# A change to a kernel

A Trainium2 kernel in Tile for eight cores. Each change is traced through the code before it is run; then its result is given, and at the end why.

## The inputs

From the reference program:

~~~python
kernel_name = 'mk_prb_d1_jaxref_r4_e89807'
_drawn_inputs = setup_float32
def setup_float32(seed: int=0):
    np.random.seed(seed)
    _w = jnp.asarray
    def _L0_attn_setup():
        import jax, jax.numpy as jnp
        import numpy as np
        B, T, D, H, R = (1, 1024, 256, 16, 64)
        HD = D // H
        STD = 0.02
        def _low_rank_proj(x, a, b):
            mid = jnp.einsum('btd,hdr->bhtr', x, a)
            return jnp.einsum('bhtr,hrd->bhtd', mid, b)
        key = jax.random.key(0)
        ks = jax.random.split(key, 8)
        return {'hidden_states': jax.random.normal(ks[0], (B, T, D), jnp.float32), 'q_a': STD * jax.random.normal(ks[1], (H, D, R), jnp.float32), 'q_b': STD * jax.random.normal(ks[2], (H, R, HD), jnp.float32), 'k_a': STD * jax.random.normal(ks[3], (H, D, R), jnp.float32), 'k_b': STD * jax.random.normal(ks[4], (H, R, HD), jnp.float32), 'v_w': STD * jax.random.normal(ks[5], (D, D), jnp.float32), 'v_b': jnp.zeros((D,), jnp.float32), 'o_w': STD * jax.random.normal(ks[6], (D, D), jnp.float32), 'o_b': jnp.zeros((D,), jnp.float32)}
    _L0_attn_in = _L0_attn_setup()
    def _L0_ffn_setup():
        import jax, jax.numpy as jnp
        import numpy as np
        N_EXPERT_CAPACITY = 2
        key = jax.random.key(0)
        k1, k2, k3, k4 = jax.random.split(key, 4)
        B, S, D, E, F = (8, 256, 256, 8, 512)
        x = jax.random.normal(k1, (B, S, D), dtype=jnp.float32)
        choice_w = jax.random.uniform(k2, (E, D), dtype=jnp.float32, minval=-1.0, maxval=1.0) * (1.0 / np.sqrt(D))
        w1 = jax.random.uniform(k3, (E, D, F), dtype=jnp.float32, minval=-1.0, maxval=1.0) * (1.0 / np.sqrt(D))
        w2 = jax.random.uniform(k4, (E, F, D), dtype=jnp.float32, minval=-1.0, maxval=1.0) * (1.0 / np.sqrt(F))
        return {'x': x, 'choice_w': choice_w, 'w1': w1, 'w2': w2}
    _L0_ffn_in = _L0_ffn_setup()
    _d = {'L0_attn_hidden_states': _L0_attn_in['hidden_states'], 'L0_attn_q_a': _L0_attn_in['q_a'], 'L0_attn_q_b': _L0_attn_in['q_b'], 'L0_attn_k_a': _L0_attn_in['k_a'], 'L0_attn_k_b': _L0_attn_in['k_b'], 'L0_attn_v_w': _L0_attn_in['v_w'], 'L0_attn_v_b': _L0_attn_in['v_b'], 'L0_attn_o_w': _L0_attn_in['o_w'], 'L0_attn_o_b': _L0_attn_in['o_b'], 'L0_ffn_choice_w': _L0_ffn_in['choice_w'], 'L0_ffn_w1': _L0_ffn_in['w1'], 'L0_ffn_w2': _L0_ffn_in['w2']}
    _x0 = _d['L0_attn_hidden_states']
    _d['L0_attn_hidden_states'] = jax.random.normal(jax.random.fold_in(jax.random.key(0), 1), (16, 512, 256), dtype=_x0.dtype)
    del _x0
    return _d
def setup_float32(seed=0):
    import zlib
    import numpy as np
    out = dict(_drawn_inputs(seed))
    spreads = {'L0_attn_v_b': (0.0, 0.292), 'L0_attn_o_b': (0.0, 0.1)}
    factors = {'L0_attn_q_a': 8.0,
     'L0_attn_q_b': 8.0,
     'L0_attn_k_a': 8.0,
     'L0_attn_k_b': 8.0,
     'L0_attn_v_w': 4.8}
    for name, (base, spread) in spreads.items():
        noise = np.random.default_rng([zlib.crc32(name.encode()), seed]).standard_normal(out[name].shape)
        drawn = base * np.exp(spread * noise) if base else spread * noise
        out[name] = jnp.asarray(drawn.astype(out[name].dtype))
    for name, factor in factors.items():
        out[name] = (out[name] * factor).astype(out[name].dtype)
    return out
def setup_inputs():
    return {k: jnp.asarray(v).astype(jnp.bfloat16) for k, v in setup_float32(0).items()}
~~~

## The kernel

This version passes the check below. Parts that the changes do not touch are left out, as marked.

~~~python
# ... lines 1 to 3 stand in the diff
from concourse.masks import make_identity
F32 = mybir.dt.float32
BF = mybir.dt.bfloat16
I32 = mybir.dt.int32
ACT = mybir.ActivationFunctionType
ALU = mybir.AluOpType
AX = mybir.AxisListType
CORES = ("core_a", "core_b", "hbm")
SHIFT = 26.0
def input_shard_spec():
    return {"L0_attn_hidden_states": (CORES, None, None)}
def kernel(tc, ins, outs):
    nc = tc.nc
    V, A, G, PE, SY = nc.vector, nc.scalar, nc.gpsimd, nc.tensor, nc.sync
    x = ins["L0_attn_hidden_states"]
    out = outs[0]
    NB = 2
    with (
        tc.sbuf_pool(name="cst", bufs=1) as cst,
        tc.sbuf_pool(name="wrk", bufs=2) as wrk,
        tc.sbuf_pool(name="ptp", bufs=20) as ptp,
        tc.psum_pool(name="psc", bufs=2) as psc,
        tc.psum_pool(name="psm", bufs=2) as psm,
        tc.psum_pool(name="psy", bufs=1) as psy,
        tc.tile_pool(name="drm", bufs=1, space=bass.MemoryType.DRAM) as drm,
    ):
        def sb(shape, dt, name):
            return cst.tile(shape, dt, name=name)
        early_cm = tc.sbuf_pool(name="early", bufs=1)
        early = early_cm.__enter__()
        def eb(shape, dt, name):
            return early.tile(shape, dt, name=name)
        def mps(shape, dt, name="mps"):
            return psm.tile(shape, dt, name=name, tag="mps")
        x_sb = sb([128, 8, 256], BF, "x_sb")
        qa = eb([128, 32, 64], BF, "qa")
        ka = eb([128, 32, 64], BF, "ka")
        qb = eb([128, 16, 16], BF, "qb")
        kb = eb([128, 16, 16], BF, "kb")
        vw = eb([128, 2, 256], BF, "vw")
        ow = sb([128, 2, 256], BF, "ow")
        cw = eb([8, 256], BF, "cw")
        vb = sb([128, 2], BF, "vb")
        ob = sb([128, 256], BF, "ob")
        w1 = sb([128, 8, 2, 512], BF, "w1")
        w2 = sb([128, 8, 4, 256], BF, "w2")
        xv = x[:, :, :].rearrange("b (t p) d -> p (b t) d", p=128)
        kav = ins["L0_attn_k_a"][:, :, :].flatten().rearrange("(p j r) -> p j r", p=128, j=32)
        qav = ins["L0_attn_q_a"][:, :, :].flatten().rearrange("(p j r) -> p j r", p=128, j=32)
        SY.dma_start(out=x_sb[:, 0:4], in_=xv[:, 0:4])
        SY.dma_start(out=ka[0:64], in_=kav[0:64])
        SY.dma_start(out=qa[0:64], in_=qav[0:64])
        SY.dma_start(out=x_sb[:, 4:8], in_=xv[:, 4:8])
        for (t_, n_) in ((kb, "L0_attn_k_b"), (qb, "L0_attn_q_b")):
            src = ins[n_][:, :, :].rearrange("h r e -> r h e")
            for hh in range(2):
                SY.dma_start(out=t_[64 * hh : 64 * hh + 64], in_=src)
        SY.dma_start(out=cw[:], in_=ins["L0_ffn_choice_w"][:, :])
        SY.dma_start(out=ka[64:128], in_=kav[64:128])
        SY.dma_start(out=qa[64:128], in_=qav[64:128])
        SY.dma_start(out=vw[:], in_=ins["L0_attn_v_w"][:, :].rearrange("(a p) i -> p a i", p=128))
        SY.dma_start(out=ow[:], in_=ins["L0_attn_o_w"][:, :].rearrange("(a p) i -> p a i", p=128))
        with nc.allow_non_contiguous_dma(reason="512-byte bias vector"):
            SY.dma_start(out=vb[:], in_=ins["L0_attn_v_b"][:].rearrange("(a p) -> p a", p=128))
        SY.dma_start(out=ob[:], in_=ins["L0_attn_o_b"][:].partition_broadcast(128))
        for e in range(8):
            SY.dma_start(out=w1[:, e], in_=ins["L0_ffn_w1"][e].rearrange("(p h) f -> p h f", h=2))
        SY.dma_start(out=w2[:, 0:4], in_=ins["L0_ffn_w2"][0:4].rearrange("e (a p) d -> p e a d", p=128))
        SY.dma_start(out=w2[:, 4:8], in_=ins["L0_ffn_w2"][4:8].rearrange("e (a p) d -> p e a d", p=128))
        ident = sb([128, 128], BF, "ident")
        make_identity(nc, ident[:])
        ip_i = sb([128, 1], I32, "ip_i")
        G.iota(ip_i[:], pattern=[[0, 1]], base=0, channel_multiplier=1)
        tmp_i = sb([128, 1], I32, "tmp_i")
        maskO = sb([128, 1], F32, "maskO")
        maskE = sb([128, 1], F32, "maskE")
        shb = sb([128, 1], F32, "shb")
        G.memset(shb[:], -SHIFT)
        warm = sb([128, 1], F32, "warm")
        A.activation(warm[:], shb[:], ACT.Exp)
        vpad = sb([128, NB * 4, 16, 32], BF, "vpad")
        V.memset(vpad[:], 0.0)
        identf = sb([128, 128], F32, "identf")
        make_identity(nc, identf[:])
        ones = sb([128, 128], BF, "ones")
        G.memset(ones[:], 1.0)
        onespad = sb([128, 4, 32], BF, "onespad")
        G.memset(onespad[:], 0.0)
        for i in range(4):
            G.memset(onespad[:, i, 8 * i : 8 * i + 8], 1.0)
        iota_p = sb([128, 1], F32, "iota_p")
        row_i = eb([128, 128], I32, "row_i")
        G.iota(row_i[:], pattern=[[1, 128]], base=1, channel_multiplier=0)
        iota_row = sb([128, 128], BF, "iota_row")
        tmp_i2 = sb([128, 1], I32, "tmp_i2")
        c1 = sb([128, 1], F32, "c1")
        bd_i = eb([128, 128], I32, "bd_i")
        G.iota(bd_i[:], pattern=[[1, 128]], base=128, channel_multiplier=-1)
        bd_i2 = eb([128, 128], I32, "bd_i2")
        bd = sb([128, 128], BF, "bd")
        st = sb([128, 8, 6], F32, "st")
        mv = sb([128, 8, 2], F32, "mv")
        rstd = sb([128, 8], F32, "rstd")
        xn = sb([128, 8, 256], BF, "xn")
# ... lines 108 to 110 left out
        def stats(i):
            V.bn_stats(st[:, i], x_sb[:, i])
            V.bn_aggr(mv[:, i], st[:, i])
        def newton(b):
            bs = slice(4 * b, 4 * b + 4)
            V.tensor_scalar(va[:, bs], mv[:, bs, 1], 1e-5, None, ALU.add)
            yield
            V.tensor_scalar(si[:, bs], va[:, bs].bitcast(I32), 1, None, ALU.logical_shift_right)
            yield
            V.tensor_scalar(rstd[:, bs].bitcast(I32), si[:, bs], -1.0, float(0x5F3759DF), ALU.mult, ALU.add)
            yield
            for _ in range(3):
                V.tensor_tensor(sq[:, bs], rstd[:, bs], rstd[:, bs], ALU.mult)
                yield
                V.scalar_tensor_tensor(sq[:, bs], sq[:, bs], -0.5, va[:, bs], ALU.mult, ALU.mult)
                yield
                V.scalar_tensor_tensor(rstd[:, bs], sq[:, bs], 1.5, rstd[:, bs], ALU.add, ALU.mult)
                yield
        def dsl(ap2, H):
            return ap2.rearrange("p (m h) -> p h m", h=2)[:, H]
        xT = eb([128, 2, 1024], BF, "xT")
        xnT = sb([128, 2, 1024], BF, "xnT")
        def xpose(src, dst, b, e0, e1):
            tp = mps([128, 2, 512], BF)
            for i in range(4):
                for H in range(2):
                    PE.transpose(tp[:, H, 128 * i : 128 * i + 128], dsl(src[:, b * 4 + i], H), ident[:])
            sl = slice(512 * b, 512 * b + 512)
            if e0 is e1 is A:
                A.copy(dst[:, :, sl], tp[:])
            else:
                for H, e in enumerate((e0, e1)):
                    if e is A:
                        A.copy(dst[:, H, sl], tp[:, H])
                    else:
                        V.tensor_copy(dst[:, H, sl], tp[:, H])
        WT = {}
        aTs = {}
        def w_xpose(nm, g):
            a_ = ka if nm == "k" else qa
            ps = slice(64 * g, 64 * g + 64)
            tp = psc.tile([128, 16, 64], BF, name="tp", tag="sc")
            aT = eb([128, 64, 16], BF, f"aT{nm}{g}")
            for jh in range(2):
                for jj in range(8 * jh, 8 * jh + 8):
                    PE.transpose(tp[:, jj], a_[ps, 2 * jj : 2 * jj + 2, :].rearrange("p a r -> p (a r)"), ident[ps, ps])
                A.copy(aT[:, :, 8 * jh : 8 * jh + 8], tp[:, 8 * jh : 8 * jh + 8].rearrange("p j d -> p d j"))
            aTs[nm, g] = aT
        def w_fold(nm, g, tags, eng):
            b_ = kb if nm == "k" else qb
            aT = aTs[nm, g]
            for H in range(2):
                wp = psy.tile([128, 128], F32, name="wp", tag=tags[H]) if tags else mps([128, 128], F32)
                for h in range(8):
                    PE.matmul(
                        wp[:, 16 * h : 16 * h + 16],
                        lhsT=aT[64 * H : 64 * H + 64, 8 * h : 8 * h + 8, :].rearrange("r d j -> r (d j)"),
                        rhs=b_[64 * H : 64 * H + 64, 8 * g + h, :],
                        start=True, stop=True,
                    )
                w_ = sb([128, 128], BF, f"W{nm}{g}{H}")
                if eng is A:
                    A.copy(w_[:], wp[:])
                else:
                    V.tensor_copy(w_[:], wp[:])
                WT[nm, g, H] = w_
        qT = sb([128, 2, 1024], BF, "qT")
        kE = sb([128, 2, 1024], BF, "kE")
        kO = sb([128, 2, 1024], BF, "kO")
        def proj_qk(b, g, qeng=None):
            for nm in ("k", "q"):
                pp = mps([128, 512], F32)
                for H in range(2):
                    PE.matmul(pp[:], lhsT=WT[nm, g, H][:], rhs=xnT[:, H, 512 * b : 512 * b + 512], start=(H == 0), stop=(H == 1))
                sl = slice(512 * b, 512 * b + 512)
                if nm == "q":
                    if qeng is A:
                        A.copy(qT[:, g, sl], pp[:])
                    else:
                        V.tensor_copy(qT[:, g, sl], pp[:])
                else:
                    kt = wrk.tile([128, 512], BF, name="kt")
                    A.copy(kt[:], pp[:])
                    V.tensor_scalar(kE[:, g, sl], kt[:], maskE[:], None, ALU.mult)
                    V.tensor_scalar(kO[:, g, sl], kt[:], maskO[:], None, ALU.mult)
        vT = sb([128, 2, 256], BF, "vT")
        def proj_v(b):
            for s2 in range(2):
                pp = mps([128, 2, 256], F32)
                for s in range(2):
                    t = b * 4 + s2 * 2 + s
                    for H in range(2):
                        PE.matmul(pp[:, s], lhsT=xnT[:, H, 128 * t : 128 * t + 128], rhs=vT[:, H], start=(H == 0), stop=(H == 1))
                t0 = b * 4 + s2 * 2
                src = pp[:].rearrange("p s (hp par e) -> p (s hp) par e", par=2, e=16)
# ... lines 206 to 213 stand in the diff
            for i in range(4):
                stats(i)
            xpose(x_sb, xT, 0, A, A)
            w_xpose("k", 0)
            n0 = newton(0)
            for _ in range(3):
                next(n0)
            V.tensor_scalar(tmp_i[:], ip_i[:], 16, None, ALU.bitwise_and)
            next(n0)
            V.tensor_scalar(maskO[:], tmp_i[:], 16.0, None, ALU.is_equal)
            next(n0)
            V.tensor_scalar(maskE[:], tmp_i[:], 0.0, None, ALU.is_equal)
            next(n0)
            V.tensor_scalar(tmp_i2[:], ip_i[:], 4, None, ALU.logical_shift_right)
            next(n0)
            V.tensor_scalar(c1[:], tmp_i2[:], 1.0, None, ALU.add)
            next(n0)
            V.tensor_scalar(bd_i2[:], bd_i[:], 15, None, ALU.bitwise_and)
            next(n0)
            V.tensor_scalar(bd[:], bd_i2[:], 0.0, None, ALU.is_equal)
            for _ in n0:
                pass
            w_xpose("q", 0)
            w_fold("k", 0, "YL", A)
            for i in range(4):
                V.tensor_scalar(xn[:, i], x_sb[:, i], mv[:, i, 0:1], rstd[:, i : i + 1], ALU.subtract, ALU.mult)
            xpose(x_sb, xT, 1, A, A)
            w_fold("q", 0, "YL", A)
            stats(4)
            stats(5)
            xpose(xn, xnT, 0, A, V)
            stats(6)
            stats(7)
            tpc = lps([128, 2, 8], BF)
            for H in range(2):
                PE.transpose(tpc[:, H], dsl(cw[:], H), ident[0:8, 0:8])
            V.tensor_copy(cwT[:], tpc[:])
            proj_qk(0, 0, A)
            rp = lps([128, 9, 8], F32)
            for H in range(2):
                PE.matmul(rp[:, 8], lhsT=ones[:], rhs=cwT[:, H], start=(H == 0), stop=(H == 1))
            for i in range(8):
                for H in range(2):
                    PE.matmul(rp[:, i], lhsT=xT[:, H, 128 * i : 128 * i + 128], rhs=cwT[:, H], start=(H == 0), stop=(H == 1))
            for _ in newton(1):
                pass
        yu = sb([128, 2, NB, 512], BF, "yu")
# ... lines 261 to 307 stand in the diff
                            h = g * 8 + 2 * r + par
                            first = j == 0 and par == 0 and (not isL or g == 0)
                            last = j == 3 and par == 1 and (not isL or g == 1)
                            PE.matmul(
                                dst[32 * r : 32 * r + 32, 128 * j : 512],
                                lhsT=onespad[:, 2 * g + par] if isL else vpad[:, b * 4 + j, h],
# ... lines 314 to 324 stand in the diff
            rl = wrk.tile([128, 4, 16], F32, name="rl")
            V.reciprocal(rl[:], ltp[:].rearrange("p t (c k) -> p t c k", k=8)[:, :, :, 0])
# ... lines 327 to 431 stand in the diff
                    oh[:, t],
                    iota_row[:, None, :].to_broadcast([128, 8, 128]),
# ... lines 434 to 501 stand in the diff
        y = lb([128, 8, 2, 256], BF, "y")
        outv = out[:, :, :].rearrange("(r b) (t p) d -> b t p r d", b=2, p=128)
        with tc.collective(replica_groups=[list(range(8))], shared_outs=[w1[:], qT[:], kE[:], kO[:], xnT[:]], sems=8) as cc:
            for b in range(NB):
                for eh in range(2):
                    yp = psc.tile([128, 4, 256], F32, name="yp", tag="sc")
                    for e4 in range(4):
                        e = eh * 4 + e4
                        for f in range(4):
                            PE.matmul(yp[:, e4], lhsT=hTs[e][:, f, 128 * b : 128 * b + 128], rhs=w2[:, e, f], start=(f == 0), stop=(f == 3))
                    for e4 in range(4):
                        e = eh * 4 + e4
                        g_ = gsb[:, b * 8 + e : b * 8 + e + 1]
                        A.activation(y[:, e, b], yp[:, e4], ACT.Copy, scale=g_)
                for t in range(4):
                    i = b * 4 + t
                    op = mps([128, 256], F32)
                    PE.matmul(op[:], lhsT=ident[:], rhs=x_sb[:, i], start=True, stop=False)
                    for g in range(2):
                        PE.matmul(op[:], lhsT=yT[:, g, b, 128 * t : 128 * t + 128], rhs=owT[:, g], start=False, stop=False)
                    for e in range(8):
                        PE.matmul(op[:], lhsT=ohT[:, b * 8 + e, 128 * t : 128 * t + 128], rhs=y[:, e, b], start=False, stop=(e == 7))
                    V.tensor_tensor(mine[i][:], op[:], bias[:], ALU.add)
                    inc = cc.remote_dma_broadcast_einops(every[i], mine[i][:], remote_sem=cc.sems[i], repeat="R p f -> S p R f")
                    cc.wait_inc(cc.sems[i], inc, acquire=[every[i]])
                    SY.dma_start(out=outv[b, t], in_=every[i])
        late_cm.__exit__(None, None, None)
~~~

## The check

Each version is built for the chip and then run in the instruction-level simulator with its race detector on. The run must end, and the outputs must be finite and agree with the reference within bounds. A version can fail by a data race, a semaphore race, a deadlock, NaN or inf, wrong values, a read of memory that it has not written, or a refusal by the build. The simulator fills memory that was never written with NaN and refuses most reads of bytes that still belong to an earlier tile. Tile gives a tile its slot at its first write; tiles of one tag take their slots in the order in which the code first writes them, while other ready work may be reordered; a deadlock over slots is found when the kernel is built.

## Change 1, to the kernel above

~~~diff
--- before.py
+++ after.py
@@ -1,3 +1,4 @@
+from itertools import chain
 import concourse.bass as bass
 import concourse.tile as tile
 from concourse import mybir
@@ -206,8 +207,7 @@
                 dst = vpad[:, t0 : t0 + 2].rearrange("p s (hp par) w -> p (s hp) (par w)", par=2)
                 for par in range(2):
                     V.tensor_copy(dst[:, :, par * 48 : par * 48 + 16], src[:, :, par])
-        def lps(shape, dt):
-            return psy.tile(shape, dt, name="lps", tag="L")
+        lps = mps
         cwT = sb([128, 2, 8], BF, "cwT")
         sew = sb([128, 8], F32, "sew")
         with tc.manual_schedule(engines={mybir.EngineType.PE, mybir.EngineType.Activation, mybir.EngineType.DVE}):
@@ -261,47 +261,56 @@
         yT = sb([128, 2, NB, 512], BF, "yT")
         pts = {}
         Ls = {}
-        def quad(b, g, qd):
+        us = {}
+        late_cm = tc.sbuf_pool(name="late", bufs=1, reuse_waits="tile")
+        def lb(shape, dt, name):
+            return late.tile(shape, dt, name=name)
+        units = [(b, g, qd, kind) for b in range(NB) for g in range(2) for qd in range(2) for kind in range(5)]
+        def score(i):
+            b, g, qd, kind = units[i]
             rr = (2 * qd, 2 * qd + 1)
-            for kind in range(5):
-                u = psc.tile([128, 2, 512], F32, name="u", tag="sc")
-                pt = ptp.tile([128, 2, 512], BF, name="pt")
-                if kind < 2:
-                    items = [(0, kind, 0)]
-                elif kind < 4:
-                    items = [(0, kind - 2, 1), (384, kind - 2, 3)]
-                else:
-                    items = [(0, 0, 2), (256, 1, 2)]
-                for c0, par, j in items:
-                    kk = kE if par == 0 else kO
-                    n = 512 - 128 * j
-                    for bank in range(2):
-                        r = rr[bank]
-                        PE.matmul(
-                            u[:, bank, c0 : c0 + n],
-                            lhsT=kk[32 * r : 32 * r + 32, g, 512 * b + 128 * j : 512 * b + 128 * j + 128],
-                            rhs=qT[32 * r : 32 * r + 32, g, 512 * b + 128 * j : 512 * b + 512],
-                            start=True, stop=True, skip_group_check=True,
-                        )
-                        pts[b, g, r, par, j] = (pt, bank, c0)
-                A.activation(pt[:], u[:], ACT.Exp, bias=shb[:], scale=0.25)
-                if kind < 2:
-                    aps = [(pt[:, :, 0:128], [[0, 2], [1, 128]])]
-                elif kind < 4:
-                    aps = [(pt[:, :, 0:128], [[0, 2], [1, 128]]), (pt[:, :, 384:512], [[0, 2], [1, 128]])]
-                else:
-                    blk = pt[:].rearrange("p a (c t) -> p a c t", c=2)[:, :, :, 0:128]
-                    aps = [(blk, [[0, 2], [0, 2], [1, 128]])]
-                for blk, pat in aps:
-                    G.affine_select(out=blk, in_=blk, pattern=pat, compare_op=ALU.is_ge, fill=0.0, base=0, channel_multiplier=-1)
+            u = psc.tile([128, 2, 512], F32, name="u", tag="sc")
+            pt = ptp.tile([128, 2, 512], BF, name="pt")
+            us[i] = u, pt
+            if kind < 2:
+                items = [(0, kind, 0)]
+            elif kind < 4:
+                items = [(0, kind - 2, 1), (384, kind - 2, 3)]
+            else:
+                items = [(0, 0, 2), (256, 1, 2)]
+            for c0, par, j in items:
+                kk = kE if par == 0 else kO
+                n = 512 - 128 * j
+                for bank in range(2):
+                    r = rr[bank]
+                    PE.matmul(
+                        u[:, bank, c0 : c0 + n],
+                        lhsT=kk[32 * r : 32 * r + 32, g, 512 * b + 128 * j : 512 * b + 128 * j + 128],
+                        rhs=qT[32 * r : 32 * r + 32, g, 512 * b + 128 * j : 512 * b + 512],
+                        start=True, stop=True, skip_group_check=True,
+                    )
+                    pts[b, g, r, par, j] = (pt, bank, c0)
+        def expo(i):
+            u, pt = us.pop(i)
+            kind = units[i][3]
+            A.activation(pt[:], u[:], ACT.Exp, bias=shb[:], scale=0.25)
+            if kind < 2:
+                aps = [(pt[:, :, 0:128], [[0, 2], [1, 128]])]
+            elif kind < 4:
+                aps = [(pt[:, :, 0:128], [[0, 2], [1, 128]]), (pt[:, :, 384:512], [[0, 2], [1, 128]])]
+            else:
+                blk = pt[:].rearrange("p a (c t) -> p a c t", c=2)[:, :, :, 0:128]
+                aps = [(blk, [[0, 2], [0, 2], [1, 128]])]
+            for blk, pat in aps:
+                G.affine_select(out=blk, in_=blk, pattern=pat, compare_op=ALU.is_ge, fill=0.0, base=0, channel_multiplier=-1)
         def av(b, g):
             if g == 0:
                 Ls[b] = psy.tile([128, 512], F32, name="L", tag="L")
             L = Ls[b]
             Y = psy.tile([128, 512], F32, name="Y", tag="Y")
-            for dst, isL in ((Y, 0), (L, 1)):
-                for j in range(4):
-                    for par in range(2):
+            for j in range(4):
+                for par in range(2):
+                    for dst, isL in ((Y, 0), (L, 1)):
                         for r in range(4):
                             pt, bank, c0 = pts[b, g, r, par, j]
                             n = 512 - 128 * j
@@ -314,11 +323,15 @@
                                 rhs=pt[:, bank, c0 : c0 + n],
                                 start=first, stop=last, skip_group_check=True,
                             )
+                    if (j, par) != (3, 1):
+                        yield
             V.tensor_copy(yu[:, g, b], Y[:])
+            yield
         def norm(b):
             L = Ls[b]
             Lsb = wrk.tile([128, 512], F32, name="Lsb")
             A.copy(Lsb[:], L[:])
+            yield
             ltp = mps([128, 4, 128], F32)
             for t in range(4):
                 PE.transpose(ltp[:, t], Lsb[:, 128 * t : 128 * t + 128], identf[:])
@@ -327,105 +340,145 @@
             rlb = wrk.tile([128, 4, 2, 4, 2, 16], BF, name="rlb")
             for t in range(4):
                 for g in range(2):
-                    G.tensor_copy(
+                    V.tensor_copy(
                         rlb[:, t, g],
                         rl[:, t].rearrange("p (r g c) -> p g r c", r=4, g=2)[:, g][:, :, :, None].to_broadcast([128, 4, 2, 16]),
                     )
+            yield
+            yield
             for g in range(2):
                 R = mps([128, 512], F32)
                 for t in range(4):
                     PE.matmul(R[:, 128 * t : 128 * t + 128], lhsT=rlb[:, t, g].rearrange("p r c e -> p (r c e)"), rhs=ident[:], start=True, stop=True)
                 V.tensor_tensor(yT[:, g, b], yu[:, g, b], R[:], ALU.mult)
-        tpv = mps([128, 4, 128], BF)
-        for H in range(2):
-            for a in range(2):
-                PE.transpose(tpv[:, H * 2 + a], dsl(vw[:, a], H), ident[:])
-        V.tensor_copy(vT[:].rearrange("p h (a o) -> p (h a) o", a=2), tpv[:])
-        quad(0, 0, 0)
-        V.tensor_copy(sew[:], rp[:, 8])
+                yield
+        def g_vT():
+            tpv = mps([128, 4, 128], BF)
+            for H in range(2):
+                for a in range(2):
+                    PE.transpose(tpv[:, H * 2 + a], dsl(vw[:, a], H), ident[:])
+            yield
+            V.tensor_copy(vT[:].rearrange("p h (a o) -> p (h a) o", a=2), tpv[:])
+        def g_w(nm):
+            a_, b_ = (ka, kb) if nm == "k" else (qa, qb)
+            ps = slice(64, 128)
+            tp = mps([128, 16, 64], BF)
+            aT = eb([128, 64, 16], BF, f"aT{nm}1")
+            for jh in range(2):
+                for jj in range(8 * jh, 8 * jh + 8):
+                    PE.transpose(tp[:, jj], a_[ps, 2 * jj : 2 * jj + 2, :].rearrange("p a r -> p (a r)"), ident[ps, ps])
+                yield
+                A.copy(aT[:, :, 8 * jh : 8 * jh + 8], tp[:, 8 * jh : 8 * jh + 8].rearrange("p j d -> p d j"))
+            yield
+            aTs[nm, 1] = aT
+            w_fold(nm, 1, None, V)
+            yield
+        def g_proj_v(b):
+            for s2 in range(2):
+                pp = mps([128, 2, 256], F32)
+                for s in range(2):
+                    t = b * 4 + s2 * 2 + s
+                    for H in range(2):
+                        PE.matmul(pp[:, s], lhsT=xnT[:, H, 128 * t : 128 * t + 128], rhs=vT[:, H], start=(H == 0), stop=(H == 1))
+                t0 = b * 4 + s2 * 2
+                src = pp[:].rearrange("p s (hp par e) -> p (s hp) par e", par=2, e=16)
+                dst = vpad[:, t0 : t0 + 2].rearrange("p s (hp par) w -> p (s hp) (par w)", par=2)
+                for par in range(2):
+                    V.tensor_copy(dst[:, :, par * 48 : par * 48 + 16], src[:, :, par])
+                yield
+        def g_proj_qk(b, g):
+            sl = slice(512 * b, 512 * b + 512)
+            for nm in ("k", "q"):
+                pp = mps([128, 512], F32)
+                for H in range(2):
+                    PE.matmul(pp[:], lhsT=WT[nm, g, H][:], rhs=xnT[:, H, sl], start=(H == 0), stop=(H == 1))
+                yield
+                if nm == "q":
+                    V.tensor_copy(qT[:, g, sl], pp[:])
+                else:
+                    kt = wrk.tile([128, 512], BF, name="kt")
+                    A.copy(kt[:], pp[:])
+                    V.tensor_scalar(kE[:, g, sl], kt[:], maskE[:], None, ALU.mult)
+                    V.tensor_scalar(kO[:, g, sl], kt[:], maskO[:], None, ALU.mult)
+        def g_xnT1():
+            tp = mps([128, 2, 512], BF)
+            for i in range(4):
+                for H in range(2):
+                    PE.transpose(tp[:, H, 128 * i : 128 * i + 128], dsl(xn[:, 4 + i], H), ident[:])
+            yield
+            A.copy(xnT[:, 0, 512:1024], tp[:, 0])
+            V.tensor_copy(xnT[:, 1, 512:1024], tp[:, 1])
         lg = eb([128, 8, 8], F32, "lg")
         t1 = eb([128, 8, 8], F32, "t1")
         m8 = sb([128, 8], F32, "m8")
-        V.tensor_tensor(t1[:], mv[:, :, 0:1].to_broadcast([128, 8, 8]), sew[:, None, :].to_broadcast([128, 8, 8]), ALU.mult)
-        V.tensor_tensor(lg[:], rp[:, 0:8], t1[:], ALU.subtract)
-        V.tensor_tensor(lg[:], lg[:], rstd[:, :, None].to_broadcast([128, 8, 8]), ALU.mult)
-        V.tensor_reduce(m8[:], lg[:], AX.X, ALU.max)
-        V.tensor_tensor(lg[:], lg[:], m8[:, :, None].to_broadcast([128, 8, 8]), ALU.subtract)
-        A.activation(lg[:], lg[:], ACT.Exp)
         s8 = sb([128, 8], F32, "s8")
-        V.tensor_reduce(s8[:], lg[:], AX.X, ALU.add)
-        V.reciprocal(s8[:], s8[:])
         prob = eb([128, 8, 8], F32, "prob")
-        V.tensor_tensor(prob[:], lg[:], s8[:, :, None].to_broadcast([128, 8, 8]), ALU.mult)
         probh = sb([128, 8, 8], BF, "probh")
-        V.tensor_scalar(probh[:], prob[:], 0.5, None, ALU.mult)
         prep = eb([128, 4, 8, 2, 8], F32, "prep")
-        pv = prob[:].rearrange("p (b t) e -> p t b e", b=2)
-        for t in range(4):
-            V.tensor_copy(prep[:, t], pv[:, t][:, None].to_broadcast([128, 8, 2, 8]))
-        vps = lps([128, 512], F32)
-        for t in range(4):
-            PE.transpose(vps[:, 128 * t : 128 * t + 128], prep[:, t].rearrange("p r b e -> p (r b e)"), identf[:])
         VV = eb([128, 512], F32, "VV")
-        V.tensor_copy(VV[:], vps[:])
         lo = sb([128, 1], F32, "lo")
         thr = sb([128, 1], F32, "thr")
+        base = sb([128, 1], F32, "base")
         cnt = sb([128, 1], F32, "cnt")
         ind = sb([128, 1], BF, "ind")
         junk = eb([128, 512], BF, "junk")
-        w = 1.0 / 9.0
-        V.memset(lo[:], 0.0)
-        V.tensor_scalar(thr[:], c1[:], w, lo[:], ALU.mult, ALU.add)
-        NIT = 8
-        base = sb([128, 1], F32, "base")
-        for it in range(NIT):
-            V.tensor_scalar(junk[:], VV[:], thr[:], None, ALU.is_ge, ALU.add, accum_out=cnt[:])
-            V.tensor_scalar(ind[:], cnt[:], 127.5, None, ALU.is_ge)
-            npz = lps([128, 1], F32)
-            PE.matmul(npz[:], lhsT=bd[:], rhs=ind[:], start=True, stop=True)
-            if it < NIT - 1:
-                V.tensor_scalar(base[:], c1[:], w / 9.0, lo[:], ALU.mult, ALU.add)
-                V.scalar_tensor_tensor(thr[:], npz[:], w, base[:], ALU.mult, ALU.add)
-            V.scalar_tensor_tensor(lo[:], npz[:], w, lo[:], ALU.mult, ALU.add)
-            w = w / 9.0
         msk = eb([128, 512], F32, "msk")
-        V.tensor_scalar(msk[:], VV[:], lo[:], None, ALU.is_ge)
         cum = eb([128, 512], F32, "cum")
         zer = eb([128, 512], BF, "zer")
-        G.memset(zer[:], 0.0)
-        V.tensor_tensor_scan(cum[:], msk[:], zer[:], 0.0, ALU.add, ALU.add)
         pos = eb([128, 512], BF, "pos")
-        V.tensor_tensor(pos[:], cum[:], msk[:], ALU.mult)
+        posT = sb([128, 4, 16], BF, "posT")
         posd = drm.tile([16, 512], BF, name="posd")
-        SY.dma_start(out=posd[:], in_=pos[0:16])
-        ptps = lps([128, 4, 128], BF)
-        for t in range(4):
-            PE.transpose(ptps[:, t], pos[:, 128 * t : 128 * t + 128], ident[:])
-        posT = sb([128, 4, 16], BF, "posT")
-        V.tensor_copy(posT[:], ptps[:, :, 0:16])
-        V.tensor_scalar(iota_p[:], ip_i[:], 1.0, None, ALU.add)
-        V.tensor_copy(iota_row[:], row_i[:])
-        proj_v(0)
-        w_xpose("k", 1)
-        w_fold("k", 1, None, V)
-        w_xpose("q", 1)
-        w_fold("q", 1, None, V)
-        proj_qk(0, 1)
-        quad(0, 0, 1)
-        for i in range(4, 8):
-            G.tensor_scalar(xn[:, i], x_sb[:, i], mv[:, i, 0:1], rstd[:, i : i + 1], ALU.subtract, ALU.mult)
-        xpose(xn, xnT, 1, A, V)
-        quad(0, 1, 0)
-        av(0, 0)
-        proj_qk(1, 0)
-        early_cm.__exit__(None, None, None)
-        late_cm = tc.sbuf_pool(name="late", bufs=1, reuse_waits="tile")
-        late = late_cm.__enter__()
-        def lb(shape, dt, name):
-            return late.tile(shape, dt, name=name)
-        xin = lb([128, 2, 8, 2, 128], BF, "xin")
+        def g_router():
+            V.tensor_copy(sew[:], rp[:, 8])
+            V.tensor_tensor(t1[:], mv[:, :, 0:1].to_broadcast([128, 8, 8]), sew[:, None, :].to_broadcast([128, 8, 8]), ALU.mult)
+            V.tensor_tensor(lg[:], rp[:, 0:8], t1[:], ALU.subtract)
+            V.tensor_tensor(lg[:], lg[:], rstd[:, :, None].to_broadcast([128, 8, 8]), ALU.mult)
+            V.tensor_reduce(m8[:], lg[:], AX.X, ALU.max)
+            V.tensor_tensor(lg[:], lg[:], m8[:, :, None].to_broadcast([128, 8, 8]), ALU.subtract)
+            yield
+            A.activation(lg[:], lg[:], ACT.Exp)
+            V.tensor_reduce(s8[:], lg[:], AX.X, ALU.add)
+            V.reciprocal(s8[:], s8[:])
+            V.tensor_tensor(prob[:], lg[:], s8[:, :, None].to_broadcast([128, 8, 8]), ALU.mult)
+            pv = prob[:].rearrange("p (b t) e -> p t b e", b=2)
+            for t in range(4):
+                V.tensor_copy(prep[:, t], pv[:, t][:, None].to_broadcast([128, 8, 2, 8]))
+            V.tensor_scalar(probh[:], prob[:], 0.5, None, ALU.mult)
+            yield
+            yield
+            vps = mps([128, 512], F32)
+            for t in range(4):
+                PE.transpose(vps[:, 128 * t : 128 * t + 128], prep[:, t].rearrange("p r b e -> p (r b e)"), identf[:])
+            V.tensor_copy(VV[:], vps[:])
+            w = 1.0 / 9.0
+            V.memset(lo[:], 0.0)
+            V.tensor_scalar(thr[:], c1[:], w, lo[:], ALU.mult, ALU.add)
+            NIT = 8
+            for it in range(NIT):
+                V.tensor_scalar(junk[:], VV[:], thr[:], None, ALU.is_ge, ALU.add, accum_out=cnt[:])
+                V.tensor_scalar(ind[:], cnt[:], 127.5, None, ALU.is_ge)
+                yield
+                npz = mps([128, 1], F32)
+                PE.matmul(npz[:], lhsT=bd[:], rhs=ind[:], start=True, stop=True)
+                if it < NIT - 1:
+                    V.tensor_scalar(base[:], c1[:], w / 9.0, lo[:], ALU.mult, ALU.add)
+                    V.scalar_tensor_tensor(thr[:], npz[:], w, base[:], ALU.mult, ALU.add)
+                V.scalar_tensor_tensor(lo[:], npz[:], w, lo[:], ALU.mult, ALU.add)
+                w = w / 9.0
+            V.tensor_scalar(msk[:], VV[:], lo[:], None, ALU.is_ge)
+            V.tensor_tensor_scan(cum[:], msk[:], zer[:], 0.0, ALU.add, ALU.add)
+            V.tensor_tensor(pos[:], cum[:], msk[:], ALU.mult)
+            SY.dma_start(out=posd[:], in_=pos[0:16])
+            yield
+            ptps = mps([128, 4, 128], BF)
+            for t in range(4):
+                PE.transpose(ptps[:, t], pos[:, 128 * t : 128 * t + 128], ident[:])
+            V.tensor_copy(posT[:], ptps[:, :, 0:16])
+            yield
         gsb = sb([128, 16], F32, "gsb")
-        def dispatch(b):
+        hTs = {}
+        ohT = sb([128, 16, 512], BF, "ohT")
+        def g_dispatch(b):
             oh = wrk.tile([128, 4, 8, 128], BF, name="oh", bufs=1)
             for t in range(4):
                 V.tensor_tensor(
@@ -434,68 +487,100 @@
                     posT[:, t, b * 8 : b * 8 + 8, None].to_broadcast([128, 8, 128]),
                     ALU.is_equal,
                 )
-            for H in range(2):
-                for eq in range(2):
+            for eq in range(2):
+                for H in range(2):
                     pp = mps([128, 4, 128], F32)
                     for t in range(4):
                         PE.matmul(pp[:], lhsT=dsl(xn[:, b * 4 + t], H), rhs=oh[:, t, 4 * eq : 4 * eq + 4], start=(t == 0), stop=(t == 3))
+                        if t == 1:
+                            yield
                     V.tensor_copy(xin[:, H, 4 * eq : 4 * eq + 4, b], pp[:])
+                    yield
             gp = mps([128, 8], F32)
             for e in range(8):
                 for t in range(4):
                     PE.matmul(gp[:, e : e + 1], lhsT=oh[:, t, e], rhs=probh[:, b * 4 + t, e : e + 1], start=(t == 0), stop=(t == 3))
             V.tensor_copy(gsb[:, b * 8 : b * 8 + 8], gp[:])
-        quad(0, 1, 1)
-        proj_v(1)
-        dispatch(0)
-        hTs = {}
-        def ffn_h(e):
-            hp = psc.tile([128, 4, 256], F32, name="hp", tag="sc")
-            for f in range(4):
-                for H in range(2):
-                    PE.matmul(hp[:, f], lhsT=w1[:, e, H, 128 * f : 128 * f + 128], rhs=xin[:, H, e], start=(H == 0), stop=(H == 1))
-            th = late.tile([128, 4, 256], BF, name="th", bufs=2)
-            A.activation(th[:], hp[:], ACT.Tanh, scale=0.5)
+            yield
+        def g_h(e, ps=None):
             hT = late.tile([128, 4, 256], BF, name=f"hT{e}")
-            V.scalar_tensor_tensor(hT[:], th[:], 1.0, hp[:], ALU.add, ALU.mult)
+            for f2 in range(2):
+                hp = mps([128, 2, 256], F32)
+                for f in range(2):
+                    for H in range(2):
+                        PE.matmul(hp[:, f], lhsT=w1[:, e, H, 256 * f2 + 128 * f : 256 * f2 + 128 * f + 128], rhs=xin[:, H, e], start=(H == 0), stop=(H == 1))
+                yield
+                th = late.tile([128, 2, 256], BF, name="th", bufs=3)
+                A.activation(th[:], hp[:], ACT.Tanh, scale=0.5)
+                V.scalar_tensor_tensor(hT[:, 2 * f2 : 2 * f2 + 2], th[:], 1.0, hp[:], ALU.add, ALU.mult)
             hTs[e] = hT
-        quad(1, 0, 0)
-        av(0, 1)
-        norm(0)
-        dispatch(1)
-        proj_qk(1, 1)
-        quad(1, 0, 1)
-        ffn_h(0)
-        ffn_h(1)
-        ffn_h(2)
-        quad(1, 1, 0)
-        av(1, 0)
-        ffn_h(3)
-        ffn_h(4)
-        quad(1, 1, 1)
-        for e in range(5, 8):
-            ffn_h(e)
-        av(1, 1)
-        norm(1)
-        ohT = sb([128, 16, 512], BF, "ohT")
-        for c in range(4):
+        owT = sb([128, 2, 256], BF, "owT")
+        bias = sb([128, 256], F32, "bias")
+        def g_bias():
+            tpo = mps([128, 4, 128], BF)
+            for gi in range(2):
+                for a in range(2):
+                    PE.transpose(tpo[:, gi * 2 + a], ow[:, a, 128 * gi : 128 * gi + 128], ident[:])
+            V.tensor_copy(owT[:].rearrange("p g (a o) -> p (g a) o", a=2), tpo[:])
+            vbb = wrk.tile([128, 2, 128], BF, name="vbb", bufs=1)
+            V.tensor_copy(vbb[:], vb[:, :, None].to_broadcast([128, 2, 128]))
+            yield
+            bps = mps([128, 256], F32)
+            for gi in range(2):
+                PE.matmul(bps[:], lhsT=vbb[:, gi], rhs=owT[:, gi], start=(gi == 0), stop=(gi == 1))
+            V.tensor_tensor(bias[:], bps[:], ob[:], ALU.add)
+            yield
+        def g_ohT(c):
             posbc = wrk.tile([128, 4, 512], BF, name="posbc")
             SY.dma_start(out=posbc[:], in_=posd[4 * c : 4 * c + 4, :].flatten().partition_broadcast(128).rearrange("p (a t) -> p a t", a=4))
             for i in range(4):
                 V.tensor_scalar(ohT[:, 4 * c + i], posbc[:, i], iota_p[:], None, ALU.is_equal)
-        owT = sb([128, 2, 256], BF, "owT")
-        tpo = mps([128, 4, 128], BF)
-        for gi in range(2):
-            for a in range(2):
-                PE.transpose(tpo[:, gi * 2 + a], ow[:, a, 128 * gi : 128 * gi + 128], ident[:])
-        V.tensor_copy(owT[:].rearrange("p g (a o) -> p (g a) o", a=2), tpo[:])
-        vbb = lb([128, 2, 128], BF, "vbb")
-        V.tensor_copy(vbb[:], vb[:, :, None].to_broadcast([128, 2, 128]))
-        bps = mps([128, 256], F32)
-        for gi in range(2):
-            PE.matmul(bps[:], lhsT=vbb[:, gi], rhs=owT[:, gi], start=(gi == 0), stop=(gi == 1))
-        bias = lb([128, 256], F32, "bias")
-        V.tensor_tensor(bias[:], bps[:], ob[:], ALU.add)
+        G.memset(zer[:], 0.0)
+        V.tensor_scalar(iota_p[:], ip_i[:], 1.0, None, ALU.add)
+        V.tensor_copy(iota_row[:], row_i[:])
+        for i in range(4, 8):
+            G.tensor_scalar(xn[:, i], x_sb[:, i], mv[:, i, 0:1], rstd[:, i : i + 1], ALU.subtract, ALU.mult)
+        queue = [
+            (0, g_vT()), (0, g_w("k")), (0, g_w("q")), (0, g_proj_v(0)), (5, g_proj_qk(0, 1)),
+            (9, g_xnT1()), (10, g_proj_qk(1, 0)), (10, g_proj_v(1)), (11, av(0, 0)),
+            (21, av(0, 1)), (22, g_proj_qk(1, 1)), (22, chain(g_dispatch(0), g_dispatch(1))), (24, norm(0)),
+            (31, av(1, 0)), (32, g_h(0)), (32, g_h(1)), (32, g_h(2)), (32, g_h(3)), (32, g_h(4)),
+        ]
+        ROUTER_AT = [0, 1, 2, 3, 5, 6, 8, 9, 11, 12, 14, 15, 19, 20]
+        router = g_router()
+        active = []
+        with tc.manual_schedule(engines={mybir.EngineType.PE, mybir.EngineType.Activation}):
+            score(0)
+            for i in range(40):
+                if i + 1 < 40:
+                    score(i + 1)
+                expo(i)
+                for _ in range(ROUTER_AT.count(i)):
+                    next(router, None)
+                if i == 21:
+                    for _ in router:
+                        pass
+                    early_cm.__exit__(None, None, None)
+                    late = late_cm.__enter__()
+                    xin = lb([128, 2, 8, 2, 128], BF, "xin")
+                while queue and queue[0][0] <= i:
+                    active.append(queue.pop(0)[1])
+                n = 0
+                while active and n < 2:
+                    for gen in active[:2]:
+                        n += 1
+                        if next(gen, "end") == "end":
+                            active.remove(gen)
+                            n -= 1
+            for _, gen in queue:
+                active.append(gen)
+            tail = [av(1, 1)] + active + [norm(1), g_h(5), g_h(6), g_h(7), g_bias()]
+            while tail:
+                for gen in tail[:2]:
+                    if next(gen, "end") == "end":
+                        tail.remove(gen)
+            for c in range(4):
+                g_ohT(c)
         every = [w1[:, 2 * i : 2 * i + 2].rearrange("p e h f -> p (e h f)").rearrange("p (r d) -> p r d", r=8) for i in range(4)]
         every += [t_[:].rearrange("p g t -> p (g t)").rearrange("p (r d) -> p r d", r=8) for t_ in (qT, kE, kO, xnT)]
         mine = [lb([128, 256], BF, f"mine{i}") for i in range(8)]
~~~

### Trace

1. Hunks in order.
   - Import of `chain`.
   - `lps = mps`: `tpc`, `rp`, `vps`, `npz`, `ptps` move from psy tag "L" to psm tag "mps" (2 slots).
   - `quad` is split into `score(i)` (PE, `u` in psc tag "sc") and `expo(i)` (ACT, `pt` in ptp, Pool masks).
   - `av` and `norm` become generators, and `av` alternates Y and L. `rlb` moves from Pool to DVE.
   - `g_vT`, `g_w`, `g_proj_v`, `g_proj_qk`, `g_xnT1`, `g_router`, `g_dispatch`, `g_h`, `g_bias`, `g_ohT` replace straight code. The g=1 weight transpose leaves psc for mps, and `hp` becomes two halves in mps.
   - `th` becomes [128,2,256] with 3 buffers, `vbb` goes to wrk and `bias` to cst.
   - A driver loop runs under `manual_schedule` for PE and ACT. Early closes and late opens at i == 21.

2. PSUM size. psc has 2 × 4096 B = 4 banks, psm 2 banks, psy Y and L 2 banks, 8 in all. New mps tiles: `tp` 16·64·2 = 2048 B, `hp` 2·256·4 = 2048 B, `rp` 288 B. Each fits one bank.

3. SBUF, in bytes.
   - cst, with 32-byte padding and the three small tiles used by `newton`: about 99,872, including the new `bias` of 1024.
   - wrk: kt 2048, Lsb 4096, rl 512, rlb 4096, oh 8192, posbc 8192, vbb 512 = 27,648.
   - ptp: 20·2048 = 40,960.
   - late: xin 8192, hT 16,384, th 3072, y 8192, mine 4096 = 39,936. Early is smaller, about 36.6 KB.
   - Sum 208,416 against about 208 KiB usable (the Trainium skill's SBUF page). The old arrangement came to 209,440, so the total falls by 1024.

4. `score`/`expo` and psc. The order is score(0), score(1), expo(0), score(2), expo(1). score(i+1) first writes the slot freed by expo(i-1), which precedes it in code. Trip 0, trip 20 and trip 38 are alike; at i = 39 no score is issued. Columns of `u`: kind 0 fills 0:512; kind 2 fills 0:384 and 384:512; kind 4 fills 0:256 and 256:512. Exp reads no unwritten column.

5. Do three mps tiles ever live at once? PE order is fixed, so a third first write ahead of an earlier tile's remaining PE work would deadlock. The candidates are two active generators plus the router.
   - Router segments: segment 3 holds `vps`, 4 to 11 hold `npz`, 12 holds `ptps`. `ROUTER_AT` puts these at i = 3, 5, 6, 8, 9, 11, 12, 14, 15, 19. Each tile is consumed before the next yield.
   - i=0: router segment 0 reads `rp` out. vT opens `tpv`, w(k) opens `tp`: two held.
   - i=1: the router uses no PSUM. vT finishes. w(k) copies its first half and transposes the second; the inner while repeats, so w(k) copies its second half and w(q) opens `tp`.
   - i=2: w(k) folds. `wp` for H=0 is copied out before H=1, beside w(q)'s `tp`: two at most.
   - i=3: `vps` beside w(q)'s `tp`: two. Then w(q) copies and folds, and proj_v(0) takes one tile and returns it.
   - i=4: proj_v(0) finishes.

6. Continuing. At i=5 `npz` is alone; proj_qk(0,1) does k, then opens q. At i=6 `npz` sits beside q's `pp`. At i=9 `g_xnT1` opens and closes. At i=10 proj_qk(1,0) opens k beside proj_v(1)'s transient tile. At i=11 and 12 `npz` sits beside one `pp`. From i=13 to 20 only av(0,0) is active, and it holds no mps. Two is the maximum.

   A rotating slot choice would make H=1 of the fold at i=2 wait on w(q)'s unfinished `tp`. Tile allocates from a pool of free slots at first write, so the slot just released by H=0 serves.

7. After i=21 the router is exhausted.
   - av(0,1) steps at 21 (2), 22, 23, 24 (2), 25, 26, and ends at 27. proj_qk(1,1) opens at 22 and ends at 24.
   - `g_dispatch(0)` starts at 24 with `pp` half accumulated at the `t == 1` yield. Its partner is av, or norm(0) at 27 to 31, whose `ltp` and `R` are each consumed before a yield. One held plus one transient.
   - dispatch(0)'s `gp` comes at 31 and dispatch(1) begins at 32. Its single `oh` buffer waits only on PE work already issued. Its `gp` comes at 39.

8. The tail. Round one runs av(1,1) and ends dispatch; then av(1,0) ends. Later pairs are av(1,1) with h0, h1 and h2, then h2/h3, h3/h4, h4/norm(1), h5/h6 and so on. `g_h` emits Tanh and `scalar_tensor_tensor` on its first `hp` before opening the second, so each holds one. No third holder appears.

9. ptp with 20 slots. expo(20) needs unit 0's `pt` released. av(0,0) starts at i=11 once the chain reaches it, takes segments 2 per trip over 12 to 15, and ends at 16. expo(30) needs units 10 to 19 released: av(0,1)'s last matmul is issued at i=26. Both precede in PE order, so ACT cannot block on PE work that itself waits for ACT.

10. Producers before consumers.
   - score(10), at i=9, needs g=1 `qT`/`kE`/`kO`: finished at i=6.
   - score(20), at i=19, needs proj_qk(1,0): finished at 12, after xnT's second half at 9.
   - score(30), at i=29, needs proj_qk(1,1): finished at 24.
   - av(0,0) at 12 needs `vpad` b=0, finished by i=3 and 4, and expo through 9. av(1,0) at 32 needs expo through 29. av(1,1) runs after 39.
   - `g_h` reads both b halves of `xin`; h0 starts only after dispatch(1) has ended. `posT` is written at 19, `posd` at 15, and dispatch starts at 24.

11. Accumulation in Y and L. The PSUM page warns that a second `first_mm` in a bank × quadrant clears an open group's bits. Y and L are separate banks. For each r, `first` is set once, on the full 512-column j=0, par=0 write. L's start is limited to g == 0, and av(0,1) and av(1,1) only add. With `lps` moved, nothing else writes tag "L" after the early w_folds. av(1,1)'s Y comes after av(1,0)'s eighth segment copied `yu`, at i=39. Ls[1] follows norm(0)'s `A.copy(Lsb[:], L[:])` at 27. The half-done `pp` owns its bank.

12. Early and late. All early reads (ka, qa, kb, qb, vw, VV, pos, zer, row_i among them) are issued before i == 21's `early_cm.__exit__`; `for _ in router: pass` closes the last. `late` and `xin` are closure names bound at 21, and first used at 24. `aTk1`/`aTq1` are made at i=0 and 1, inside early.

13. Operands. `rlb` on DVE reads SBUF fp32 and writes SBUF bf16. `scalar_tensor_tensor` has one PSUM input, within the one-PSUM-input rule. `zer`, `iota_p`, `iota_row` and xn[4:8] are written before the loop. No call to `quad`, `dispatch` or `ffn_h` remains in the printed lines.

14. Weighing. The riskiest new access is `npz` or `vps` taking an mps slot while generators hold tiles across yields. It is closed by `ROUTER_AT` with `active[:2]`: at every PSUM-using router segment at most one tile is held. Remaining doubt lies with slot placement under the manual order. The forecast is that the version passes.

Verdict before the run: it passes the check (chance of passing: 84 in 100).

### Result

The version passed the check.

## Why change 1 passed

A near version deadlocked:

~~~text
concourse.bass_interp.DeadlockException: Deadlock detected!
Tile oh_1071 (needed by I-1072, InstTensorTensor from kernel.py::483) is waiting for a slot of tag 'oh' (without tag= or offset=, a tile's tag is its name) of pool 'wrk' (bufs=1); all of that tag's slots are held by oh_1010.
If the tiles on a line above must be live at the same time, raise bufs= for their tag or give some of them another tag.
Core 0, ins I-1078, InstMatmult from kernel.py::493 deadlocked waiting for instruction I-1072, InstTensorTensor from kernel.py::483 to complete in instruction I-1078
[cut]
~~~

From that version to this one:

~~~diff
--- before.py
+++ after.py
@@ -1,2 +1,3 @@
+from itertools import chain
 import concourse.bass as bass
 import concourse.tile as tile
@@ -488,13 +489,12 @@
                 )
             for eq in range(2):
-                pps = [mps([128, 4, 128], F32) for _ in range(2)]
-                for t in range(4):
-                    for H in range(2):
-                        PE.matmul(pps[H][:], lhsT=dsl(xn[:, b * 4 + t], H), rhs=oh[:, t, 4 * eq : 4 * eq + 4], start=(t == 0), stop=(t == 3))
-                    if t < 3:
-                        yield
                 for H in range(2):
-                    V.tensor_copy(xin[:, H, 4 * eq : 4 * eq + 4, b], pps[H][:])
-                yield
+                    pp = mps([128, 4, 128], F32)
+                    for t in range(4):
+                        PE.matmul(pp[:], lhsT=dsl(xn[:, b * 4 + t], H), rhs=oh[:, t, 4 * eq : 4 * eq + 4], start=(t == 0), stop=(t == 3))
+                        if t == 1:
+                            yield
+                    V.tensor_copy(xin[:, H, 4 * eq : 4 * eq + 4, b], pp[:])
+                    yield
             gp = mps([128, 8], F32)
             for e in range(8):
@@ -544,5 +544,5 @@
             (0, g_vT()), (0, g_w("k")), (0, g_w("q")), (0, g_proj_v(0)), (5, g_proj_qk(0, 1)),
             (9, g_xnT1()), (10, g_proj_qk(1, 0)), (10, g_proj_v(1)), (11, av(0, 0)),
-            (21, av(0, 1)), (22, g_proj_qk(1, 1)), (22, g_dispatch(0)), (23, g_dispatch(1)), (24, norm(0)),
+            (21, av(0, 1)), (22, g_proj_qk(1, 1)), (22, chain(g_dispatch(0), g_dispatch(1))), (24, norm(0)),
             (31, av(1, 0)), (32, g_h(0)), (32, g_h(1)), (32, g_h(2)), (32, g_h(3)), (32, g_h(4)),
         ]
~~~

The fragile place is `oh`, declared `bufs=1` in `g_dispatch`. It stays live from its first `V.tensor_tensor` through the last `gp` matmul, across every yield of the generator but the last. Under `manual_schedule` PE keeps code order. If `g_dispatch(1)` emits a matmul on a new `oh` before `g_dispatch(0)` has emitted its `gp` matmuls, that matmul waits for a slot that only later PE work frees.

The line that prevents this is `chain(g_dispatch(0), g_dispatch(1))`: the pair fills one entry of `active`, so the second body starts only after the first is exhausted. By hand trace that is at i = 32, after `gp` at i = 31.

The near version queued them separately, at 22 and 23. Once `av(0, 1)` ends at i = 27, `active[:2]` holds both. `g_dispatch(0)` has taken five steps when `g_dispatch(1)` takes its first, and its `gp` is not yet emitted. The message fits: `oh_1071`, needed by I-1072, waits while `oh_1010` holds the only slot, and matmult I-1078 waits for I-1072.

The near version also held both `mps` slots in `pps` across yields. This version holds one `pp`. By the code that is a second fault: the first `pps` matmul of `g_dispatch(1)`, at i = 27, needs a slot that `g_dispatch(0)` still holds. That part alone was not run. The deciding rule, one slot with in-order PE, comes from the code and the message.

On a chip. No chip run of this version is shown, and a pass in the simulator leaves that open.

The trace in hindsight. The forecast was right. Step 7 decided it: `gp` at 31, `g_dispatch(1)` at 32, so `oh` waits only on PE work already emitted.

Step 6 is false in "From i=13 to 20 only av(0,0) is active": that generator ends at i = 16, and nothing is active from 17 to 20. Step 8 is false in the pair "h5/h6": the order is `norm(1)` with `g_h(5)`, `norm(1)` with `g_h(6)`, then `g_h(6)` with `g_h(7)`. Step 9's "starts at i=11" is the pop; the first step is at 12. Step 12 is false in "first used at 24": `lb` uses `late` at 21, and `xin` is first written at 25. Its `for _ in router: pass` closes nothing, since the fourteenth entry of `ROUTER_AT` has already ended the router at 20. Step 9 asks too much in "expo(30) needs units 10 to 19 released": one of those units is enough. None changes the slot count.

Step 3's 208,416 bytes recounts, with three left-out tiles assumed. The pass settles the doubt about slot placement in this build.

To carry over. When straight code becomes interleaved generators under a fixed engine order, check for each `bufs=1` tile that lives across a yield whether a second generator can first-write that tag before the first one's last reader is emitted.
